# A change to a kernel

A Trainium2 kernel in Tile for eight cores. Each change is traced through the code before it is run; then its result is given, and at the end why.

## The inputs

From the reference program:

~~~python
kernel_name = 'mk_adaln_d1_jaxref_r8_888ff4'
~~~

The reference program's inputs, by name, type and shape, before any split over the cores:

~~~text
L0_attn_x: bfloat16 [1, 2048, 256]
L0_attn_rms_w: bfloat16 [256]
L0_attn_wq: bfloat16 [256, 256]
L0_attn_wk: bfloat16 [256, 64]
L0_attn_wv: bfloat16 [256, 64]
L0_attn_wo: bfloat16 [256, 256]
L0_ffn_gate_weight: bfloat16 [16, 256]
L0_ffn_e_score_correction_bias: bfloat16 [16]
L0_ffn_gate_w: bfloat16 [16, 128, 256]
L0_ffn_up_w: bfloat16 [16, 128, 256]
L0_ffn_down_w: bfloat16 [16, 256, 128]
L0_ffn_sh_gate_w: bfloat16 [256, 256]
L0_ffn_sh_up_w: bfloat16 [256, 256]
L0_ffn_sh_down_w: bfloat16 [256, 256]
L0_c: bfloat16 [1, 256]
L0_wmod: bfloat16 [256, 1536]
~~~

## The kernel

This version passes the check below. Parts that the changes do not touch are left out, as marked.

~~~python
import ml_dtypes
import numpy as np
import concourse.bass as bass
from concourse import mybir
A = mybir.AluOpType
F = mybir.ActivationFunctionType
X = mybir.AxisListType.X
BF = mybir.dt.bfloat16
F32 = mybir.dt.float32
HF = mybir.dt.float16
AX8 = ("core_a", "core_b", "hbm")
NEG = -1e30
def input_shard_spec():
    return {
        "L0_ffn_gate_w": (AX8, None, None),
        "L0_ffn_up_w": (AX8, None, None),
        "L0_ffn_down_w": (AX8, None, None),
        "L0_ffn_sh_gate_w": (AX8, None),
        "L0_ffn_sh_up_w": (AX8, None),
        "L0_ffn_sh_down_w": (AX8, None),
    }
def _tables():
# ... lines 23 to 28 left out
    for c in range(8):
# ... lines 30 to 33 left out
        rope[c, :, 0:256] = np.tile(q, (4, 1))
        rope[c, :, 256:576] = np.tile(cos, (8, 1))
        rope[c, :, 576:896] = np.tile(np.concatenate([sin, -sin], 0), (4, 1))
        jj = np.arange(96)[None, :]
        for v in range(3):
# ... lines 39 to 41 left out
            mask[c, :, 96 * v : 96 * v + 96] = np.tile(np.where(ok, 0.0, NEG), (4, 1))
        j = np.arange(128)[None, :]
        for v in range(2):
            for t in range(2):
# ... lines 46 to 50 left out
                mask[c, :, o : o + 128] = np.tile(np.where(ok, 0.0, NEG), (4, 1))
    ident = np.eye(128, dtype=np.float32)
    onehot = np.tile(np.eye(32, dtype=np.float32), (4, 4))
# ... lines 54 to 56 left out
def kernel(tc, ins, outs):
    nc = tc.nc
    S, V, G, T, SP = nc.scalar, nc.vector, nc.gpsimd, nc.tensor, nc.sync
# ... lines 60 to 69 left out
    ):
        def bank(name, dt=F32):
            return ps.tile([128, 512 if dt == F32 else 1024], dt, name=name, tag="bk")
        def sbt(shape, dt, name):
            return sb.tile(shape, dt, name=name)
# ... lines 75 to 83 left out
        gs8 = sbt([128, 2, 8], F32, "gs8")
# ... lines 85 to 91 left out
        crt = sbt([128, 2], BF, "crt")
        rmt = sbt([128, 2], BF, "rmt")
        gwn = sbt([32, 128], BF, "gwn")
        wmod = sbt([128, 2, 1536], BF, "wmod")
        wm_d = ins["L0_wmod"].rearrange("(c p) n -> p c n", p=128)
        natg = sbt([128, 2, 256], BF, "natg")
        natu = sbt([128, 2, 256], BF, "natu")
# ... lines 99 to 103 left out
        wo = sbt([128, 2, 256], BF, "wo")
        rope = sbt([128, 896], HF, "rope")
        mask = sbt([128, 800], BF, "mask")
        biasb = sbt([128, 16], BF, "biasb")
        S.dma_start(out=wmod[:, :, 0:512], in_=wm_d[:, :, 0:512])
        S.dma_start(out=crt[:], in_=ins["L0_c"].rearrange("o (c p) -> p (o c)", p=128))
        S.dma_start(out=const[:], in_=const_d[:])
        S.dma_start(out=rmt[:], in_=ins["L0_attn_rms_w"].rearrange("(c p) -> p c", p=128))
        SP.dma_start(out=xt[:], in_=x_d[bass.ds(pid * 256, 256), :].rearrange("(t p) f -> p t f", p=128))
        SP.dma_start(out=xh[0:64, :], in_=x_d[bass.ds(((pid + 7) % 8) * 256 + 192, 64), :])
        SP.dma_start(out=wkb[:], in_=ins["L0_attn_wk"].rearrange("(c p) n -> p c n", p=128))
        SP.dma_start(out=wq[:], in_=ins["L0_attn_wq"].rearrange("(c p) n -> p c n", p=128))
        SP.dma_start(out=rope[:], in_=rope_d[bass.ds(pid, 1)].rearrange("o p w -> (o p) w"))
        SP.dma_start(out=wvb[:], in_=ins["L0_attn_wv"].rearrange("(c p) n -> p c n", p=128))
        SP.dma_start(out=natg[:], in_=ins["L0_ffn_gate_w"].rearrange("n f h -> f n h"))
        SP.dma_start(out=natu[:], in_=ins["L0_ffn_up_w"].rearrange("n f h -> f n h"))
        SP.dma_start(out=wmod[:, :, 512:1536], in_=wm_d[:, :, 512:1536])
        SP.dma_start(out=mask[:], in_=mask_d[bass.ds(pid, 1)].rearrange("o p w -> (o p) w"))
        SP.dma_start(out=nats[0:32, :], in_=ins["L0_ffn_sh_gate_w"][:])
        SP.dma_start(out=nats[32:64, :], in_=ins["L0_ffn_sh_up_w"][:])
        SP.dma_start(out=nats[64:96, :], in_=ins["L0_ffn_sh_down_w"][:])
        SP.dma_start(out=natd[:], in_=ins["L0_ffn_down_w"].rearrange("n (c p) f -> p n c f", p=128))
        SP.dma_start(out=wo[:], in_=ins["L0_attn_wo"].rearrange("(c p) n -> p c n", p=128))
        SP.dma_start(out=gwn[:], in_=ins["L0_ffn_gate_weight"].rearrange("n (c p) -> (n c) p", p=128))
        SP.dma_start(
            out=biasb[:], in_=ins["L0_ffn_e_score_correction_bias"][:].partition_broadcast(128)
        )
        ident = const[:, 0:128]
        idh = sbt([128, 128], HF, "idh")
        V.tensor_copy(out=idh[:], in_=ident)
        onehot = const[:, 128:256]
        wpkA = sbt([128, 1216], BF, "wpkA")
        wpkB = sbt([128, 512], BF, "wpkB")
        wallA = sbt([128, 8, 1216], BF, "wallA")
        wallB = sbt([128, 8, 512], BF, "wallB")
        fin = [sbt([128, 256], BF, f"fin{t}") for t in range(2)]
# ... lines 140 to 142 left out
            shared_outs=[wallA[:], wallB[:], every[0][:], every[1][:]],
            sems=4,
        ) as cc, tc.manual_schedule(
            engines={mybir.EngineType.PE, mybir.EngineType.Activation}
        ):
            wps = bank("wps")
            def spin(k, n=256):
                for _ in range(k):
                    T.matmul(wps[:, 0:n], lhsT=warm[:, 0:128], rhs=warm[:, 0:n], start=True, stop=True)
            spin(6)
            ec = sbt([128, 2], F32, "ec")
            S.activation(out=ec[:], in_=crt[:], func=F.Exp, scale=-1.0)
            V.tensor_scalar(out=ec[:], in0=ec[:], scalar1=1.0, scalar2=None, op0=A.add)
            V.reciprocal(out=ec[:], in_=ec[:])
            cs = sbt([128, 2], HF, "cs")
            V.tensor_tensor(out=cs[:], in0=ec[:], in1=crt[:], op=A.mult)
            modp = bank("modp")
            for k, j in enumerate((0, 1, 2, 3)):
                for c in range(2):
                    T.matmul(modp[:, k : k + 1], lhsT=wmod[:, c, j * 128 : j * 128 + 128], rhs=cs[:, c : c + 1], start=c == 0, stop=c == 1)
            moda = sbt([128, 2, 2], F32, "moda")
            modr = sbt([128, 2, 2], F32, "modr")
            V.tensor_copy(out=moda[:, 0, :], in_=modp[:, 0:2])
            V.tensor_scalar(out=moda[:, 1, :], in0=modp[:, 2:4], scalar1=1.0, scalar2=None, op0=A.add)
            V.tensor_tensor(out=modr[:], in0=moda[:], in1=rmt[:].unsqueeze(1).broadcast_to([128, 2, 2]), op=A.mult)
            st = sbt([128, 3, 6], F32, "st")
            mv = sbt([128, 3, 2], F32, "mv")
            for k, src in enumerate((xt[:, 0, :], xt[:, 1, :], xh[:])):
                V.bn_stats(out=st[:, k, :], in_=src)
                V.bn_aggr(out=mv[:, k, :], in_=st[:, k, :])
            rstd = sbt([128, 3], F32, "rstd")
            S.activation(out=rstd[:], in_=mv[:, :, 1], func=F.Ln, bias=epsln[:, 0:1])
            S.activation(out=rstd[:], in_=rstd[:], func=F.Exp, scale=-0.5)
            xc = sbt([128, 3, 256], HF, "xc")
            dg = sbt([128, 3, 128], HF, "dg")
            for k, src in enumerate((xt[:, 0, :], xt[:, 1, :], xh[:])):
                V.tensor_scalar(out=xc[:, k, :], in0=src, scalar1=mv[:, k, 0:1], scalar2=None, op0=A.subtract)
            for k in range(3):
                V.tensor_scalar(out=dg[:, k, :], in0=ident, scalar1=rstd[:, k : k + 1], scalar2=None, op0=A.mult)
            wqA = sbt([128, 4, 2, 4, 2, 16], HF, "wqA")
            wkA = sbt([128, 2, 2, 4, 2, 16], HF, "wkA")
# ... lines 184 to 190 left out
            wqd = wqA[:].rearrange("p r c g s d -> p s r (c g) d")
            G.tensor_copy(out=wqd[:, 0], in_=wqs)
            V.tensor_copy(out=wqd[:, 1], in_=wqs)
            spin(4)
            zT = [bank(f"zT{c}") for c in range(2)]
            for c in range(2):
                cc_ = slice(c * 128, c * 128 + 128)
                T.matmul(zT[c][:, 64:192], lhsT=xc[:, 0, cc_], rhs=dg[:, 0, :], start=True, stop=True)
                T.matmul(zT[c][:, 192:320], lhsT=xc[:, 1, cc_], rhs=dg[:, 1, :], start=True, stop=True)
                T.matmul(zT[c][:, 0:64], lhsT=xc[0:64, 2, cc_], rhs=dg[0:64, 2, 0:64], start=True, stop=True)
            hT = sbt([128, 2, 320], HF, "hT")
            sq = sbt([128, 2, 320], BF, "sq")
            for c in range(2):
                S.activation(out=sq[:, c, :], in_=zT[c][:, 0:320], func=F.Square, scale=moda[:, 1, c : c + 1], bias=moda[:, 0, c : c + 1])
                V.tensor_scalar(out=hT[:, c, :], in0=zT[c][:, 0:320], scalar1=modr[:, 1, c : c + 1], scalar2=modr[:, 0, c : c + 1], op0=A.mult, op1=A.add)
            kps = [bank("kA"), bank("kB")]
            qps = [bank("q0"), bank("q1")]
            msp = bank("msp")
            def kmm(s):
                for c in range(2):
                    T.matmul(kps[s][:, 0:320], lhsT=wkA[:, s, c].rearrange("p g u d -> p (g u d)"), rhs=hT[:, c, :], start=c == 0, stop=c == 1)
            kmm(0)
            kmm(1)
            for c in range(2):
                T.matmul(msp[:, 0:320], lhsT=onesm[:], rhs=sq[:, c, :], start=c == 0, stop=c == 1)
            for r in (2, 3, 0, 1):
                for c in range(2):
                    T.matmul(qps[r // 2][:, (r % 2) * 256 : (r % 2) * 256 + 256], lhsT=wqA[:, r, c].rearrange("p g s d -> p (g s d)"), rhs=hT[:, c, 64:320], start=c == 0, stop=c == 1)
            vps = bank("vp")
            for b in range(4):
                for c in range(2):
                    T.matmul(vps[:, 256 + b : 257 + b], lhsT=sq[:, c, 64 * b : 64 * b + 128], rhs=onesm[:, 0:1], start=c == 0, stop=c == 1)
            for b in range(4):
                for c in range(2):
                    T.matmul(vps[:, b * 64 : b * 64 + 64], lhsT=hT[:, c, 64 * b : 64 * b + 128], rhs=wvb[:, c, :], start=c == 0, stop=c == 1)
            lnms = sbt([128, 320], F32, "lnms")
            rs2 = sbt([128, 320], HF, "rs2")
            S.activation(out=lnms[:], in_=msp[:, 0:320], func=F.Ln, bias=epsln[:, 1:2])
            S.activation(out=rs2[:], in_=lnms[:], func=F.Exp, scale=-0.5)
# ... lines 230 to 252 left out
                out=vaug[:, :, :, 0:16], in0=vps[:, 0:256].rearrange("p (b g d) -> p b g d", b=4, g=4),
                in1=rs2c[:].unsqueeze(2).unsqueeze(3).broadcast_to([128, 4, 4, 16]), op=A.mult,
            )
            modq = bank("modq")
            for k in range(8):
                for c in range(2):
                    T.matmul(modq[:, k : k + 1], lhsT=wmod[:, c, (4 + k) * 128 : (5 + k) * 128], rhs=cs[:, c : c + 1], start=c == 0, stop=c == 1)
            modb = sbt([128, 8], F32, "modb")
            S.copy(out=modb[:], in_=modq[:, 0:8])
            modc = modb[:].rearrange("p (a b) -> p a b", a=4)[:, 0::3]
# ... lines 263 to 273 left out
            for c in range(2):
                G.tensor_scalar(out=natdg[:, :, c, :], in0=natd[:, :, c, :], scalar1=gcol[:, 1, c : c + 1], scalar2=None, op0=A.mult)
            G.tensor_scalar(out=cbp[:], in0=modb[:, 4:6], scalar1=1.0, scalar2=None, op0=A.add)
            pw0, pws = bank("pw0", BF), bank("pws", BF)
            for n in range(2):
                for c in range(2):
                    T.transpose(pw0[:, (n * 2 + c) * 128 : (n * 2 + c + 1) * 128], natg[:, n, c * 128 : c * 128 + 128], ident)
            for n in range(2):
                for c in range(2):
                    o = 512 + (n * 2 + c) * 128
                    T.transpose(pw0[:, o : o + 128], natu[:, n, c * 128 : c * 128 + 128], ident)
            for c in range(2):
                T.transpose(pws[:, c * 96 : c * 96 + 96], nats[0:96, c * 128 : c * 128 + 128], const[0:96, 0:96])
            T.transpose(pws[:, 256:288], gwn[:], const[0:32, 0:32])
# ... lines 288 to 292 left out
            gbc = sbt([128, 512], F32, "gbc")
            woG = sbt([128, 2, 256], HF, "woG")
            wincB = []
            def pack_down():
                gab = bank("gab")
                for k in range(4):
                    T.matmul(gab[:, k * 128 : k * 128 + 128], lhsT=gch[:, k // 2, k % 2 : k % 2 + 1].broadcast_to([128, 128]), rhs=idh[:], start=True, stop=True)
                pw1 = bank("pw1", BF)
                for n in range(2):
                    for c in range(2):
                        o = (n * 2 + c) * 128
                        T.transpose(pw1[:, o : o + 128], natdg[:, n, c, :], ident)
                S.copy(out=gbc[:], in_=gab[:])
                S.copy(out=wpkB[:], in_=pw1[:, 0:512])
                G.tensor_tensor(out=woG[:], in0=wo[:], in1=gbc[:, 0:256].unsqueeze(1).broadcast_to([128, 2, 256]), op=A.mult)
                wincB.append(cc.remote_dma_broadcast_einops(wallB[:], wpkB[:], remote_sem=cc.sems[3], repeat="R p f -> S p R f"))
            negm = sbt([128, 8, 4], BF, "negm")
            def max_pass(t, gg):
                mb = {g: bank(f"mx{t}{g}") for g in gg}
                for ci in range(4):
                    c32 = 4 * t + ci
                    v = min(c32, 2)
                    for g in gg:
                        rows = slice(32 * g, 32 * g + 32)
                        T.matmul(
                            mb[g][:, ci * 96 : ci * 96 + 96],
                            lhsT=qhat[rows, c32].rearrange("p r q -> p (r q)"),
                            rhs=khat[rows, 32 * c32 : 32 * c32 + 96],
                            start=ci == 0, stop=False, skip_group_check=True, tile_position=(32 * g, 0),
                        )
                    for g in gg:
                        rows = slice(32 * g, 32 * g + 32)
                        T.matmul(
                            mb[g][:, ci * 96 : ci * 96 + 96],
                            lhsT=onehot[rows, :], rhs=mask[rows, 96 * v : 96 * v + 96],
                            start=False, stop=True, skip_group_check=True, tile_position=(32 * g, 0),
                        )
                for g in gg:
                    V.tensor_reduce(out=negm[:, 4 * t : 4 * t + 4, g], in_=mb[g][:, 0:384].rearrange("p (c k) -> p c k", c=4), axis=X, op=A.max, negate=True)
# ... lines 332 to 355 left out
            def sub_exp(t, g):
                for cj in range(2):
                    for u in range(2):
                        c32 = 4 * t + 2 * cj + u
                        T.matmul(
                            sp[t, g][:, cj * 256 : cj * 256 + 256].rearrange("p (r u q) -> p u r q", u=2, q=32)[:, u],
                            lhsT=negm[:, c32, g : g + 1].broadcast_to([128, 128]), rhs=ident,
                            start=False, stop=True, skip_group_check=True,
                        )
                pts[t, g] = wk.tile([128, 2, 4, 64], HF, name=f"pt{g}", bufs=2)
                S.activation(out=pts[t, g][:].rearrange("p c r q -> p (c r q)"), in_=sp[t, g][:], func=F.Exp)
            x2 = {}
            def pv(t):
                pvb = bank(f"pv{t}")
                for g in range(4):
                    for r in range(4):
                        for cj in range(2):
                            T.matmul(
                                pvb[64 * cj : 64 * cj + 64, (g * 4 + r) * 17 : (g * 4 + r) * 17 + 17],
                                lhsT=pts[t, g][:, cj, r, :], rhs=vaug[:, 2 * t + cj, g, :],
                                start=True, stop=True, skip_group_check=True, tile_position=(0, 64 * cj),
                            )
                pvv = pvb[:, 0:272].rearrange("p (h d) -> p h d", d=17)
                rden = wk.tile([128, 16], F32, name="rden", bufs=2)
                V.reciprocal(out=rden[:], in_=pvv[:, :, 16])
                at = wk.tile([128, 16, 16], HF, name="at", bufs=2)
                V.tensor_tensor(out=at[:], in0=pvv[:, :, 0:16], in1=rden[:].unsqueeze(2).broadcast_to([128, 16, 16]), op=A.mult)
                return at
            def attn_tr(t, at):
                atf = at[:].rearrange("p h d -> p (h d)")
                atp = bank(f"atp{t}", HF)
                for c in range(2):
                    T.transpose(atp[:, c * 128 : c * 128 + 128], atf[:, c * 128 : c * 128 + 128], idh[:])
                aT = wk.tile([128, 2, 128], HF, name="aT", bufs=2)
                V.tensor_copy(out=aT[:].rearrange("p c q -> p (c q)"), in_=atp[:, 0:256])
                return aT
            def attn_out(t, aT):
                op = x2[t] = bank(f"x2_{t}")
                T.matmul(op[:, 0:256], lhsT=ident, rhs=xt[:, t, :], start=True, stop=False, skip_group_check=True)
                for c in range(2):
                    T.matmul(op[:, 0:256], lhsT=aT[:, c, :], rhs=woG[:, c, :], start=False, stop=c == 1, skip_group_check=True)
            h2T = [sbt([128, 2, 128], HF, f"h2T{t}") for t in range(2)]
            def ln2_stats(t):
                xx = x2[t][:, 0:256]
                st2 = wk.tile([128, 6], F32, name="st2", bufs=2)
                mv2 = wk.tile([128, 2], F32, name="mv2", bufs=2)
                V.bn_stats(out=st2[:], in_=xx)
                V.bn_aggr(out=mv2[:], in_=st2[:])
                r2 = wk.tile([128, 1], F32, name="r2", bufs=2)
                S.activation(out=r2[:], in_=mv2[:, 1:2], func=F.Ln, bias=epsln[:, 0:1])
                S.activation(out=r2[:], in_=r2[:], func=F.Exp, scale=-0.5)
                x2c = wk.tile([128, 256], HF, name="x2c", bufs=2)
                V.tensor_scalar(out=x2c[:], in0=xx, scalar1=mv2[:, 0:1], scalar2=None, op0=A.subtract)
                dg2 = wk.tile([128, 128], HF, name="dg2", bufs=2)
                V.tensor_scalar(out=dg2[:], in0=ident, scalar1=r2[:], scalar2=None, op0=A.mult)
                return x2c, dg2
            def ln2_apply(t, x2c, dg2):
                z2p = bank(f"z2p{t}")
                for c in range(2):
                    T.matmul(z2p[:, c * 128 : c * 128 + 128], lhsT=x2c[:, c * 128 : c * 128 + 128], rhs=dg2[:], start=True, stop=True)
                V.tensor_scalar(out=h2T[t][:, 0, :], in0=z2p[:, 0:128], scalar1=cbp[:, 0:1], scalar2=modb[:, 2:3], op0=A.mult, op1=A.add)
                S.activation(out=h2T[t][:, 1, :], in_=z2p[:, 128:256], func=F.Identity, scale=cbp[:, 1:2], bias=modb[:, 3:4])
            sc = sbt([128, 2, 16], F32, "sc")
            sfc = sbt([128, 2, 16], F32, "sfc")
# ... lines 420 to 434 left out
            wT = [sbt([128, 128], BF, f"wT{t}") for t in range(2)]
            def logits(t):
                for c in range(2):
                    T.matmul(x2[t][:, 256:272], lhsT=h2T[t][:, c, :], rhs=gwT[:, c, :], start=False, stop=c == 1, skip_group_check=True)
            def router(t):
                S.activation(out=sc[:, t, :], in_=x2[t][:, 256:272], func=F.Tanh, scale=0.5)
                V.tensor_scalar(out=sc[:, t, :], in0=sc[:, t, :], scalar1=0.5, scalar2=0.5, op0=A.mult, op1=A.add)
                V.tensor_tensor(out=sfc[:, t, :], in0=sc[:, t, :], in1=biasb[:], op=A.add)
                pr = sfc[:, t, :].rearrange("p (g a e) -> p (g a) e", g=4, a=2)
                V.tensor_tensor(out=mx[:, t, :], in0=pr[:, :, 0], in1=pr[:, :, 1], op=A.max)
                V.tensor_tensor(out=sm[:, t, :], in0=pr[:, :, 0], in1=pr[:, :, 1], op=A.add)
                mxv = mx[:, t, :].rearrange("p (g a) -> p g a", a=2)
                smv = sm[:, t, :].rearrange("p (g a) -> p g a", a=2)
                V.tensor_tensor(out=g1[:, t, :], in0=mxv[:, :, 0], in1=mxv[:, :, 1], op=A.add)
                V.tensor_tensor(out=g2[:, t, :], in0=smv[:, :, 0], in1=smv[:, :, 1], op=A.max)
                V.tensor_tensor(out=gs8[:, t, 0:4], in0=g1[:, t, :], in1=g2[:, t, :], op=A.max)
                V.max(out=top[:, t, :], in_=gs8[:, t, :])
                V.tensor_scalar(out=pen[:, t, :], in0=gs8[:, t, 0:4], scalar1=top[:, t, 1:2], scalar2=NEG, op0=A.is_lt, op1=A.mult)
                V.tensor_tensor(
                    out=msk[:, t, :].rearrange("p (g e) -> p g e", g=4), in0=sfc[:, t, :].rearrange("p (g e) -> p g e", g=4),
                    in1=pen[:, t, :].unsqueeze(2).broadcast_to([128, 4, 4]), op=A.add,
                )
                V.max(out=t4[:, t, :], in_=msk[:, t, :])
                V.scalar_tensor_tensor(out=sel[:, t, :], in0=msk[:, t, :], scalar=t4[:, t, 3:4], in1=sc[:, t, :], op0=A.is_ge, op1=A.mult, accum_out=den[:, t : t + 1])
                V.tensor_scalar(out=den[:, t : t + 1], in0=den[:, t : t + 1], scalar1=1e-20, scalar2=None, op0=A.add)
                V.reciprocal(out=den[:, t : t + 1], in_=den[:, t : t + 1])
                V.tensor_scalar(
                    out=wgp[:, t, :, 0:16], in0=sel[:, t, :].unsqueeze(1).broadcast_to([128, 4, 16]),
                    scalar1=den[:, t : t + 1], scalar2=2.5, op0=A.mult, op1=A.mult,
                )
            def w_transposed(t):
                wtp = bank(f"wtp{t}", BF)
                T.transpose(wtp[:, 0:128], wgp[:, t].rearrange("p j n -> p (j n)"), ident)
                V.tensor_copy(out=wT[t][:], in_=wtp[:, 0:128])
            def w_broadcast(t, h):
                wb = [bank(f"wb{t}{h}{j}") for j in range(2)]
                for i in range(4):
                    for j in range(2):
                        n = 8 * h + 2 * i + j
                        rows = slice(32 * j, 32 * j + 32)
                        T.matmul(wb[j][:, i * 128 : i * 128 + 128], lhsT=onehot[rows, n : n + 1].broadcast_to([32, 128]), rhs=wT[t][rows, :], start=True, stop=True, skip_group_check=True, tile_position=(32 * j, 0))
                for j in range(2):
                    S.copy(out=wbs[t][:, 8 * h + j : 8 * h + 8 : 2, :], in_=wb[j][:].rearrange("p (i t) -> p i t", i=4))
            shw = sbt([128, 2, 2, 256], BF, "shw")
            dsh = sbt([128, 2, 256], BF, "dsh")
            NP = 9
            def wslice(p, kind, e, c):
                if p == 0:
                    return shw[:, kind, c, 128 * e : 128 * e + 128]
                o = kind * 512 + (e * 2 + c) * 128
                return wallA[:, p - 1, o : o + 128]
            def dslice(p, e):
                if p == 0:
                    return dsh[:, e, :]
                return wallB[:, p - 1, e * 256 : e * 256 + 256]
            act = [sbt([128, NP, 256], BF, f"act{t}") for t in range(2)]
            acw = [sbt([128, NP, 256], BF, f"acw{t}") for t in range(2)]
            gu = {}
            def gate_up(t, p):
                bk = gu[t, p] = bank(f"gu{t}{p}")
                for kind in range(2):
                    for e in range(2):
                        o = (2 * kind + e) * 128
                        for c in range(2):
                            T.matmul(bk[:, o : o + 128], lhsT=wslice(p, kind, e, c), rhs=h2T[t][:, c, :], start=c == 0, stop=c == 1)
            def glu(t, p):
                s_ = wk.tile([128, 256], BF, name="s_")
                S.activation(out=s_[:], in_=gu[t, p][:, 0:256], func=F.Silu)
                V.tensor_tensor(out=act[t][:, p, :], in0=gu[t, p][:, 256:512], in1=s_[:], op=A.mult)
            def weigh(t, p):
                eng = G if p % 3 == 1 else V
                eng.tensor_tensor(out=acw[t][:, p, :], in0=act[t][:, p, :], in1=wbs[t][:, 2 * p - 2 : 2 * p, :].rearrange("p n t -> p (n t)"), op=A.mult)
            def down(t, p):
                a = act[t] if p == 0 else acw[t]
                for e in range(2):
                    T.matmul(x2[t][:, 0:256], lhsT=a[:, p, e * 128 : e * 128 + 128], rhs=dslice(p, e), start=False, stop=e == 1, skip_group_check=True)
            incs = []
            def send(t):
                (S.copy if t == 0 else V.tensor_copy)(out=fin[t][:], in_=x2[t][:, 0:256])
                incs.append(cc.remote_dma_broadcast_einops(every[t][:], fin[t][:], remote_sem=cc.sems[1 + t], repeat="R p f -> S p R f"))
            max_pass(0, range(4))
            score_t(0, (0, 1))
            pack_down()
            sub_exp(0, 0)
            sub_exp(0, 1)
            score_t(0, (2, 3))
            max_pass(1, (0, 1))
            sub_exp(0, 2)
            sub_exp(0, 3)
            max_pass(1, (2, 3))
            score_t(1, (0, 1))
            sub_exp(1, 0)
            sub_exp(1, 1)
            at0 = pv(0)
            score_t(1, (2, 3))
            sub_exp(1, 2)
            sub_exp(1, 3)
            aT0 = attn_tr(0, at0)
            attn_out(0, aT0)
            at1 = pv(1)
            l0 = ln2_stats(0)
            aT1 = attn_tr(1, at1)
            ln2_apply(0, *l0)
            attn_out(1, aT1)
            logits(0)
            l1 = ln2_stats(1)
            cc.wait_inc(cc.sems[0], wincA, acquire=[wallA[:]])
            for c in range(2):
                G.tensor_copy(
# ... lines 544 to 548 left out
                    out=dsh[:, e, :].rearrange("p (r f) -> p r f", r=8), in0=wallA[:, :, 1024 + e * 96 + 64 : 1024 + e * 96 + 96],
                    in1=gbc[:, 256:512].rearrange("p (r f) -> p r f", r=8), op=A.mult,
                )
            order = (1, 2, 3, 0, 4, 5, 6, 7, 8)
            for p in order[:2]:
                gate_up(0, p)
            ln2_apply(1, *l1)
            S.preload_act_table_set("silu_and_others")
            for p in order[2:4]:
                gate_up(0, p)
            logits(1)
            router(0)
            for p in order[:2]:
                glu(0, p)
            w_transposed(0)
            w_broadcast(0, 0)
            for p in order[2:4]:
                glu(0, p)
            router(1)
            gate_up(0, order[4])
            w_broadcast(0, 1)
            cc.wait_inc(cc.sems[3], wincB[0], acquire=[wallB[:]])
            gate_up(0, order[5])
            w_transposed(1)
            units = [(0, p) for p in order[4:]] + [(1, p) for p in order]
            made = 2
            ready = [(0, p) for p in order[:4]]
            for k in range(len(units)):
                if made < len(units):
                    gate_up(*units[made])
                    made += 1
                glu(*units[k])
                ready.append(units[k])
                if k == 3:
                    w_broadcast(1, 0)
                if k == 5:
                    w_broadcast(1, 1)
                for _ in range(2 if len(ready) > 2 else 1):
                    if ready and k >= 1:
                        t, p = ready.pop(0)
                        if p:
                            weigh(t, p)
                        down(t, p)
                        if (t, p) == (0, order[-1]):
                            send(0)
            for t, p in ready:
                if p:
                    weigh(t, p)
                down(t, p)
            send(1)
            for t in range(2):
                cc.wait_inc(cc.sems[1 + t], incs[t], acquire=[every[t][:]])
# ... lines 601 to 603 left out
~~~

## The check

Each version is built for the chip and then run in the instruction-level simulator with its race detector on. The run must end, and the outputs must be finite and agree with the reference within bounds. A version can fail by a data race, a semaphore race, a deadlock, NaN or inf, wrong values, a read of memory that it has not written, or a refusal by the build. The simulator fills memory that was never written with NaN and refuses most reads of bytes that still belong to an earlier tile. Tile gives a tile its slot at its first write; tiles of one tag take their slots in the order in which the code first writes them, while other ready work may be reordered; a deadlock over slots is found when the kernel is built.

## Change 1, to the kernel above

~~~diff
--- before.py
+++ after.py
@@ -108,9 +108,9 @@
         S.dma_start(out=wmod[:, :, 0:512], in_=wm_d[:, :, 0:512])
         S.dma_start(out=crt[:], in_=ins["L0_c"].rearrange("o (c p) -> p (o c)", p=128))
         S.dma_start(out=const[:], in_=const_d[:])
-        S.dma_start(out=rmt[:], in_=ins["L0_attn_rms_w"].rearrange("(c p) -> p c", p=128))
         SP.dma_start(out=xt[:], in_=x_d[bass.ds(pid * 256, 256), :].rearrange("(t p) f -> p t f", p=128))
         SP.dma_start(out=xh[0:64, :], in_=x_d[bass.ds(((pid + 7) % 8) * 256 + 192, 64), :])
+        SP.dma_start(out=rmt[:], in_=ins["L0_attn_rms_w"].rearrange("(c p) -> p c", p=128))
         SP.dma_start(out=wkb[:], in_=ins["L0_attn_wk"].rearrange("(c p) n -> p c n", p=128))
         SP.dma_start(out=wq[:], in_=ins["L0_attn_wq"].rearrange("(c p) n -> p c n", p=128))
         SP.dma_start(out=rope[:], in_=rope_d[bass.ds(pid, 1)].rearrange("o p w -> (o p) w"))
@@ -130,7 +130,7 @@
         )
         ident = const[:, 0:128]
         idh = sbt([128, 128], HF, "idh")
-        V.tensor_copy(out=idh[:], in_=ident)
+        G.tensor_copy(out=idh[:], in_=ident)
         onehot = const[:, 128:256]
         wpkA = sbt([128, 1216], BF, "wpkA")
         wpkB = sbt([128, 512], BF, "wpkB")
@@ -143,32 +143,30 @@
             shared_outs=[wallA[:], wallB[:], every[0][:], every[1][:]],
             sems=4,
         ) as cc, tc.manual_schedule(
-            engines={mybir.EngineType.PE, mybir.EngineType.Activation}
+            engines={mybir.EngineType.PE, mybir.EngineType.Activation, mybir.EngineType.DVE}
         ):
             wps = bank("wps")
             def spin(k, n=256):
                 for _ in range(k):
                     T.matmul(wps[:, 0:n], lhsT=warm[:, 0:128], rhs=warm[:, 0:n], start=True, stop=True)
-            spin(6)
+            spin(11)
             ec = sbt([128, 2], F32, "ec")
+            cs = sbt([128, 2], HF, "cs")
             S.activation(out=ec[:], in_=crt[:], func=F.Exp, scale=-1.0)
-            V.tensor_scalar(out=ec[:], in0=ec[:], scalar1=1.0, scalar2=None, op0=A.add)
-            V.reciprocal(out=ec[:], in_=ec[:])
-            cs = sbt([128, 2], HF, "cs")
-            V.tensor_tensor(out=cs[:], in0=ec[:], in1=crt[:], op=A.mult)
+            S.activation(out=ec[:], in_=ec[:], func=F.Ln, bias=1.0)
+            S.activation(out=ec[:], in_=ec[:], func=F.Exp, scale=-1.0)
+            for c in range(2):
+                S.mul(cs[:, c : c + 1], crt[:, c : c + 1], ec[:, c : c + 1])
             modp = bank("modp")
             for k, j in enumerate((0, 1, 2, 3)):
                 for c in range(2):
                     T.matmul(modp[:, k : k + 1], lhsT=wmod[:, c, j * 128 : j * 128 + 128], rhs=cs[:, c : c + 1], start=c == 0, stop=c == 1)
-            moda = sbt([128, 2, 2], F32, "moda")
-            modr = sbt([128, 2, 2], F32, "modr")
-            V.tensor_copy(out=moda[:, 0, :], in_=modp[:, 0:2])
-            V.tensor_scalar(out=moda[:, 1, :], in0=modp[:, 2:4], scalar1=1.0, scalar2=None, op0=A.add)
-            V.tensor_tensor(out=modr[:], in0=moda[:], in1=rmt[:].unsqueeze(1).broadcast_to([128, 2, 2]), op=A.mult)
+            spin(6)
             st = sbt([128, 3, 6], F32, "st")
             mv = sbt([128, 3, 2], F32, "mv")
             for k, src in enumerate((xt[:, 0, :], xt[:, 1, :], xh[:])):
                 V.bn_stats(out=st[:, k, :], in_=src)
+            for k in range(3):
                 V.bn_aggr(out=mv[:, k, :], in_=st[:, k, :])
             rstd = sbt([128, 3], F32, "rstd")
             S.activation(out=rstd[:], in_=mv[:, :, 1], func=F.Ln, bias=epsln[:, 0:1])
@@ -177,6 +175,11 @@
             dg = sbt([128, 3, 128], HF, "dg")
             for k, src in enumerate((xt[:, 0, :], xt[:, 1, :], xh[:])):
                 V.tensor_scalar(out=xc[:, k, :], in0=src, scalar1=mv[:, k, 0:1], scalar2=None, op0=A.subtract)
+            moda = sbt([128, 2, 2], F32, "moda")
+            modr = sbt([128, 2, 2], F32, "modr")
+            V.tensor_copy(out=moda[:, 0, :], in_=modp[:, 0:2])
+            V.tensor_scalar(out=moda[:, 1, :], in0=modp[:, 2:4], scalar1=1.0, scalar2=None, op0=A.add)
+            V.tensor_tensor(out=modr[:], in0=moda[:], in1=rmt[:].unsqueeze(1).broadcast_to([128, 2, 2]), op=A.mult)
             for k in range(3):
                 V.tensor_scalar(out=dg[:, k, :], in0=ident, scalar1=rstd[:, k : k + 1], scalar2=None, op0=A.mult)
             wqA = sbt([128, 4, 2, 4, 2, 16], HF, "wqA")
@@ -191,13 +194,20 @@
             wqd = wqA[:].rearrange("p r c g s d -> p s r (c g) d")
             G.tensor_copy(out=wqd[:, 0], in_=wqs)
             V.tensor_copy(out=wqd[:, 1], in_=wqs)
-            spin(4)
-            zT = [bank(f"zT{c}") for c in range(2)]
+            zT = [bank(f"zT{c}", HF) for c in range(2)]
             for c in range(2):
                 cc_ = slice(c * 128, c * 128 + 128)
                 T.matmul(zT[c][:, 64:192], lhsT=xc[:, 0, cc_], rhs=dg[:, 0, :], start=True, stop=True)
                 T.matmul(zT[c][:, 192:320], lhsT=xc[:, 1, cc_], rhs=dg[:, 1, :], start=True, stop=True)
                 T.matmul(zT[c][:, 0:64], lhsT=xc[0:64, 2, cc_], rhs=dg[0:64, 2, 0:64], start=True, stop=True)
+            pw0 = bank("pw0", BF)
+            for n in range(2):
+                for c in range(2):
+                    T.transpose(pw0[:, (n * 2 + c) * 128 : (n * 2 + c + 1) * 128], natg[:, n, c * 128 : c * 128 + 128], ident)
+            for n in range(2):
+                for c in range(2):
+                    o = 512 + (n * 2 + c) * 128
+                    T.transpose(pw0[:, o : o + 128], natu[:, n, c * 128 : c * 128 + 128], ident)
             hT = sbt([128, 2, 320], HF, "hT")
             sq = sbt([128, 2, 320], BF, "sq")
             for c in range(2):
@@ -206,16 +216,21 @@
             kps = [bank("kA"), bank("kB")]
             qps = [bank("q0"), bank("q1")]
             msp = bank("msp")
-            def kmm(s):
-                for c in range(2):
-                    T.matmul(kps[s][:, 0:320], lhsT=wkA[:, s, c].rearrange("p g u d -> p (g u d)"), rhs=hT[:, c, :], start=c == 0, stop=c == 1)
-            kmm(0)
-            kmm(1)
+            def kmm(s, c):
+                T.matmul(kps[s][:, 0:320], lhsT=wkA[:, s, c].rearrange("p g u d -> p (g u d)"), rhs=hT[:, c, :], start=c == 0, stop=c == 1)
+            def qmm(r):
+                for c in range(2):
+                    T.matmul(qps[r // 2][:, (r % 2) * 256 : (r % 2) * 256 + 256], lhsT=wqA[:, r, c].rearrange("p g s d -> p (g s d)"), rhs=hT[:, c, 64:320], start=c == 0, stop=c == 1)
+            kmm(0, 0)
+            kmm(1, 0)
             for c in range(2):
                 T.matmul(msp[:, 0:320], lhsT=onesm[:], rhs=sq[:, c, :], start=c == 0, stop=c == 1)
-            for r in (2, 3, 0, 1):
-                for c in range(2):
-                    T.matmul(qps[r // 2][:, (r % 2) * 256 : (r % 2) * 256 + 256], lhsT=wqA[:, r, c].rearrange("p g s d -> p (g s d)"), rhs=hT[:, c, 64:320], start=c == 0, stop=c == 1)
+            kmm(0, 1)
+            kmm(1, 1)
+            qmm(2)
+            qmm(3)
+            qmm(0)
+            qmm(1)
             vps = bank("vp")
             for b in range(4):
                 for c in range(2):
@@ -223,6 +238,10 @@
             for b in range(4):
                 for c in range(2):
                     T.matmul(vps[:, b * 64 : b * 64 + 64], lhsT=hT[:, c, 64 * b : 64 * b + 128], rhs=wvb[:, c, :], start=c == 0, stop=c == 1)
+            modq = bank("modq")
+            for k in range(8):
+                for c in range(2):
+                    T.matmul(modq[:, k : k + 1], lhsT=wmod[:, c, (4 + k) * 128 : (5 + k) * 128], rhs=cs[:, c : c + 1], start=c == 0, stop=c == 1)
             lnms = sbt([128, 320], F32, "lnms")
             rs2 = sbt([128, 320], HF, "rs2")
             S.activation(out=lnms[:], in_=msp[:, 0:320], func=F.Ln, bias=epsln[:, 1:2])
@@ -253,10 +272,6 @@
                 out=vaug[:, :, :, 0:16], in0=vps[:, 0:256].rearrange("p (b g d) -> p b g d", b=4, g=4),
                 in1=rs2c[:].unsqueeze(2).unsqueeze(3).broadcast_to([128, 4, 4, 16]), op=A.mult,
             )
-            modq = bank("modq")
-            for k in range(8):
-                for c in range(2):
-                    T.matmul(modq[:, k : k + 1], lhsT=wmod[:, c, (4 + k) * 128 : (5 + k) * 128], rhs=cs[:, c : c + 1], start=c == 0, stop=c == 1)
             modb = sbt([128, 8], F32, "modb")
             S.copy(out=modb[:], in_=modq[:, 0:8])
             modc = modb[:].rearrange("p (a b) -> p a b", a=4)[:, 0::3]
@@ -274,14 +289,7 @@
             for c in range(2):
                 G.tensor_scalar(out=natdg[:, :, c, :], in0=natd[:, :, c, :], scalar1=gcol[:, 1, c : c + 1], scalar2=None, op0=A.mult)
             G.tensor_scalar(out=cbp[:], in0=modb[:, 4:6], scalar1=1.0, scalar2=None, op0=A.add)
-            pw0, pws = bank("pw0", BF), bank("pws", BF)
-            for n in range(2):
-                for c in range(2):
-                    T.transpose(pw0[:, (n * 2 + c) * 128 : (n * 2 + c + 1) * 128], natg[:, n, c * 128 : c * 128 + 128], ident)
-            for n in range(2):
-                for c in range(2):
-                    o = 512 + (n * 2 + c) * 128
-                    T.transpose(pw0[:, o : o + 128], natu[:, n, c * 128 : c * 128 + 128], ident)
+            pws = bank("pws", BF)
             for c in range(2):
                 T.transpose(pws[:, c * 96 : c * 96 + 96], nats[0:96, c * 128 : c * 128 + 128], const[0:96, 0:96])
             T.transpose(pws[:, 256:288], gwn[:], const[0:32, 0:32])
@@ -293,18 +301,19 @@
             gbc = sbt([128, 512], F32, "gbc")
             woG = sbt([128, 2, 256], HF, "woG")
             wincB = []
-            def pack_down():
+            def gate_rows():
                 gab = bank("gab")
                 for k in range(4):
                     T.matmul(gab[:, k * 128 : k * 128 + 128], lhsT=gch[:, k // 2, k % 2 : k % 2 + 1].broadcast_to([128, 128]), rhs=idh[:], start=True, stop=True)
+                S.copy(out=gbc[:], in_=gab[:])
+                G.tensor_tensor(out=woG[:], in0=wo[:], in1=gbc[:, 0:256].unsqueeze(1).broadcast_to([128, 2, 256]), op=A.mult)
+            def pack_down():
                 pw1 = bank("pw1", BF)
                 for n in range(2):
                     for c in range(2):
                         o = (n * 2 + c) * 128
                         T.transpose(pw1[:, o : o + 128], natdg[:, n, c, :], ident)
-                S.copy(out=gbc[:], in_=gab[:])
                 S.copy(out=wpkB[:], in_=pw1[:, 0:512])
-                G.tensor_tensor(out=woG[:], in0=wo[:], in1=gbc[:, 0:256].unsqueeze(1).broadcast_to([128, 2, 256]), op=A.mult)
                 wincB.append(cc.remote_dma_broadcast_einops(wallB[:], wpkB[:], remote_sem=cc.sems[3], repeat="R p f -> S p R f"))
             negm = sbt([128, 8, 4], BF, "negm")
             def max_pass(t, gg):
@@ -375,6 +384,8 @@
                                 lhsT=pts[t, g][:, cj, r, :], rhs=vaug[:, 2 * t + cj, g, :],
                                 start=True, stop=True, skip_group_check=True, tile_position=(0, 64 * cj),
                             )
+                return pvb
+            def pv_norm(t, pvb):
                 pvv = pvb[:, 0:272].rearrange("p (h d) -> p h d", d=17)
                 rden = wk.tile([128, 16], F32, name="rden", bufs=2)
                 V.reciprocal(out=rden[:], in_=pvv[:, :, 16])
@@ -395,7 +406,7 @@
                 for c in range(2):
                     T.matmul(op[:, 0:256], lhsT=aT[:, c, :], rhs=woG[:, c, :], start=False, stop=c == 1, skip_group_check=True)
             h2T = [sbt([128, 2, 128], HF, f"h2T{t}") for t in range(2)]
-            def ln2_stats(t):
+            def ln2_a(t):
                 xx = x2[t][:, 0:256]
                 st2 = wk.tile([128, 6], F32, name="st2", bufs=2)
                 mv2 = wk.tile([128, 2], F32, name="mv2", bufs=2)
@@ -404,15 +415,19 @@
                 r2 = wk.tile([128, 1], F32, name="r2", bufs=2)
                 S.activation(out=r2[:], in_=mv2[:, 1:2], func=F.Ln, bias=epsln[:, 0:1])
                 S.activation(out=r2[:], in_=r2[:], func=F.Exp, scale=-0.5)
+                return mv2, r2
+            def ln2_c(t, mv2):
                 x2c = wk.tile([128, 256], HF, name="x2c", bufs=2)
-                V.tensor_scalar(out=x2c[:], in0=xx, scalar1=mv2[:, 0:1], scalar2=None, op0=A.subtract)
+                V.tensor_scalar(out=x2c[:], in0=x2[t][:, 0:256], scalar1=mv2[:, 0:1], scalar2=None, op0=A.subtract)
+                return x2c
+            def ln2_d(t, x2c, r2):
                 dg2 = wk.tile([128, 128], HF, name="dg2", bufs=2)
                 V.tensor_scalar(out=dg2[:], in0=ident, scalar1=r2[:], scalar2=None, op0=A.mult)
-                return x2c, dg2
-            def ln2_apply(t, x2c, dg2):
-                z2p = bank(f"z2p{t}")
+                z2p = bank(f"z2p{t}", HF)
                 for c in range(2):
                     T.matmul(z2p[:, c * 128 : c * 128 + 128], lhsT=x2c[:, c * 128 : c * 128 + 128], rhs=dg2[:], start=True, stop=True)
+                return z2p
+            def ln2_h(t, z2p):
                 V.tensor_scalar(out=h2T[t][:, 0, :], in0=z2p[:, 0:128], scalar1=cbp[:, 0:1], scalar2=modb[:, 2:3], op0=A.mult, op1=A.add)
                 S.activation(out=h2T[t][:, 1, :], in_=z2p[:, 128:256], func=F.Identity, scale=cbp[:, 1:2], bias=modb[:, 3:4])
             sc = sbt([128, 2, 16], F32, "sc")
@@ -436,32 +451,33 @@
             def logits(t):
                 for c in range(2):
                     T.matmul(x2[t][:, 256:272], lhsT=h2T[t][:, c, :], rhs=gwT[:, c, :], start=False, stop=c == 1, skip_group_check=True)
-            def router(t):
-                S.activation(out=sc[:, t, :], in_=x2[t][:, 256:272], func=F.Tanh, scale=0.5)
-                V.tensor_scalar(out=sc[:, t, :], in0=sc[:, t, :], scalar1=0.5, scalar2=0.5, op0=A.mult, op1=A.add)
-                V.tensor_tensor(out=sfc[:, t, :], in0=sc[:, t, :], in1=biasb[:], op=A.add)
+            def router(t, exp):
+                ops = []
+                if exp:
+                    S.activation(out=sc[:, t, :], in_=x2[t][:, 256:272], func=F.Exp, scale=-1.0)
+                    ops.append(lambda: V.tensor_scalar(out=sc[:, t, :], in0=sc[:, t, :], scalar1=1.0, scalar2=None, op0=A.add))
+                    ops.append(lambda: V.reciprocal(out=sc[:, t, :], in_=sc[:, t, :]))
+                else:
+                    S.activation(out=sc[:, t, :], in_=x2[t][:, 256:272], func=F.Tanh, scale=0.5)
+                    ops.append(lambda: V.tensor_scalar(out=sc[:, t, :], in0=sc[:, t, :], scalar1=0.5, scalar2=0.5, op0=A.mult, op1=A.add))
+                ops.append(lambda: V.tensor_tensor(out=sfc[:, t, :], in0=sc[:, t, :], in1=biasb[:], op=A.add))
                 pr = sfc[:, t, :].rearrange("p (g a e) -> p (g a) e", g=4, a=2)
-                V.tensor_tensor(out=mx[:, t, :], in0=pr[:, :, 0], in1=pr[:, :, 1], op=A.max)
-                V.tensor_tensor(out=sm[:, t, :], in0=pr[:, :, 0], in1=pr[:, :, 1], op=A.add)
+                ops.append(lambda: V.tensor_tensor(out=mx[:, t, :], in0=pr[:, :, 0], in1=pr[:, :, 1], op=A.max))
+                ops.append(lambda: V.tensor_tensor(out=sm[:, t, :], in0=pr[:, :, 0], in1=pr[:, :, 1], op=A.add))
                 mxv = mx[:, t, :].rearrange("p (g a) -> p g a", a=2)
                 smv = sm[:, t, :].rearrange("p (g a) -> p g a", a=2)
-                V.tensor_tensor(out=g1[:, t, :], in0=mxv[:, :, 0], in1=mxv[:, :, 1], op=A.add)
-                V.tensor_tensor(out=g2[:, t, :], in0=smv[:, :, 0], in1=smv[:, :, 1], op=A.max)
-                V.tensor_tensor(out=gs8[:, t, 0:4], in0=g1[:, t, :], in1=g2[:, t, :], op=A.max)
-                V.max(out=top[:, t, :], in_=gs8[:, t, :])
-                V.tensor_scalar(out=pen[:, t, :], in0=gs8[:, t, 0:4], scalar1=top[:, t, 1:2], scalar2=NEG, op0=A.is_lt, op1=A.mult)
-                V.tensor_tensor(
-                    out=msk[:, t, :].rearrange("p (g e) -> p g e", g=4), in0=sfc[:, t, :].rearrange("p (g e) -> p g e", g=4),
-                    in1=pen[:, t, :].unsqueeze(2).broadcast_to([128, 4, 4]), op=A.add,
-                )
-                V.max(out=t4[:, t, :], in_=msk[:, t, :])
-                V.scalar_tensor_tensor(out=sel[:, t, :], in0=msk[:, t, :], scalar=t4[:, t, 3:4], in1=sc[:, t, :], op0=A.is_ge, op1=A.mult, accum_out=den[:, t : t + 1])
-                V.tensor_scalar(out=den[:, t : t + 1], in0=den[:, t : t + 1], scalar1=1e-20, scalar2=None, op0=A.add)
-                V.reciprocal(out=den[:, t : t + 1], in_=den[:, t : t + 1])
-                V.tensor_scalar(
-                    out=wgp[:, t, :, 0:16], in0=sel[:, t, :].unsqueeze(1).broadcast_to([128, 4, 16]),
-                    scalar1=den[:, t : t + 1], scalar2=2.5, op0=A.mult, op1=A.mult,
-                )
+                ops.append(lambda: V.tensor_tensor(out=g1[:, t, :], in0=mxv[:, :, 0], in1=mxv[:, :, 1], op=A.add))
+                ops.append(lambda: V.tensor_tensor(out=g2[:, t, :], in0=smv[:, :, 0], in1=smv[:, :, 1], op=A.max))
+                ops.append(lambda: V.tensor_tensor(out=gs8[:, t, 0:4], in0=g1[:, t, :], in1=g2[:, t, :], op=A.max))
+                ops.append(lambda: V.max(out=top[:, t, :], in_=gs8[:, t, :]))
+                ops.append(lambda: V.tensor_scalar(out=pen[:, t, :], in0=gs8[:, t, 0:4], scalar1=top[:, t, 1:2], scalar2=NEG, op0=A.is_lt, op1=A.mult))
+                ops.append(lambda: V.tensor_tensor( out=msk[:, t, :].rearrange("p (g e) -> p g e", g=4), in0=sfc[:, t, :].rearrange("p (g e) -> p g e", g=4), in1=pen[:, t, :].unsqueeze(2).broadcast_to([128, 4, 4]), op=A.add, ))
+                ops.append(lambda: V.max(out=t4[:, t, :], in_=msk[:, t, :]))
+                ops.append(lambda: V.scalar_tensor_tensor(out=sel[:, t, :], in0=msk[:, t, :], scalar=t4[:, t, 3:4], in1=sc[:, t, :], op0=A.is_ge, op1=A.mult, accum_out=den[:, t : t + 1]))
+                ops.append(lambda: V.tensor_scalar(out=den[:, t : t + 1], in0=den[:, t : t + 1], scalar1=1e-20, scalar2=None, op0=A.add))
+                ops.append(lambda: V.reciprocal(out=den[:, t : t + 1], in_=den[:, t : t + 1]))
+                ops.append(lambda: V.tensor_scalar( out=wgp[:, t, :, 0:16], in0=sel[:, t, :].unsqueeze(1).broadcast_to([128, 4, 16]), scalar1=den[:, t : t + 1], scalar2=2.5, op0=A.mult, op1=A.mult, ))
+                return ops
             def w_transposed(t):
                 wtp = bank(f"wtp{t}", BF)
                 T.transpose(wtp[:, 0:128], wgp[:, t].rearrange("p j n -> p (j n)"), ident)
@@ -502,7 +518,7 @@
                 S.activation(out=s_[:], in_=gu[t, p][:, 0:256], func=F.Silu)
                 V.tensor_tensor(out=act[t][:, p, :], in0=gu[t, p][:, 256:512], in1=s_[:], op=A.mult)
             def weigh(t, p):
-                eng = G if p % 3 == 1 else V
+                eng = G if p in ((1, 4, 7) if t == 0 else (1, 4)) else V
                 eng.tensor_tensor(out=acw[t][:, p, :], in0=act[t][:, p, :], in1=wbs[t][:, 2 * p - 2 : 2 * p, :].rearrange("p n t -> p (n t)"), op=A.mult)
             def down(t, p):
                 a = act[t] if p == 0 else acw[t]
@@ -510,11 +526,11 @@
                     T.matmul(x2[t][:, 0:256], lhsT=a[:, p, e * 128 : e * 128 + 128], rhs=dslice(p, e), start=False, stop=e == 1, skip_group_check=True)
             incs = []
             def send(t):
-                (S.copy if t == 0 else V.tensor_copy)(out=fin[t][:], in_=x2[t][:, 0:256])
+                S.copy(out=fin[t][:], in_=x2[t][:, 0:256])
                 incs.append(cc.remote_dma_broadcast_einops(every[t][:], fin[t][:], remote_sem=cc.sems[1 + t], repeat="R p f -> S p R f"))
             max_pass(0, range(4))
             score_t(0, (0, 1))
-            pack_down()
+            gate_rows()
             sub_exp(0, 0)
             sub_exp(0, 1)
             score_t(0, (2, 3))
@@ -522,22 +538,34 @@
             sub_exp(0, 2)
             sub_exp(0, 3)
             max_pass(1, (2, 3))
+            pack_down()
             score_t(1, (0, 1))
             sub_exp(1, 0)
+            score_t(1, (2, 3))
             sub_exp(1, 1)
-            at0 = pv(0)
-            score_t(1, (2, 3))
             sub_exp(1, 2)
+            pv0 = pv(0)
             sub_exp(1, 3)
+            at0 = pv_norm(0, pv0)
             aT0 = attn_tr(0, at0)
             attn_out(0, aT0)
-            at1 = pv(1)
-            l0 = ln2_stats(0)
+            pv1 = pv(1)
+            mv_0, r_0 = ln2_a(0)
+            at1 = pv_norm(1, pv1)
+            x2c0 = ln2_c(0, mv_0)
             aT1 = attn_tr(1, at1)
-            ln2_apply(0, *l0)
             attn_out(1, aT1)
+            z2p0 = ln2_d(0, x2c0, r_0)
+            mv_1, r_1 = ln2_a(1)
+            ln2_h(0, z2p0)
+            x2c1 = ln2_c(1, mv_1)
             logits(0)
-            l1 = ln2_stats(1)
+            z2p1 = ln2_d(1, x2c1, r_1)
+            R0 = router(0, True)
+            S.preload_act_table_set("silu_and_others")
+            R0.pop(0)()
+            R0.pop(0)()
+            ln2_h(1, z2p1)
             cc.wait_inc(cc.sems[0], wincA, acquire=[wallA[:]])
             for c in range(2):
                 G.tensor_copy(
@@ -549,52 +577,57 @@
                     out=dsh[:, e, :].rearrange("p (r f) -> p r f", r=8), in0=wallA[:, :, 1024 + e * 96 + 64 : 1024 + e * 96 + 96],
                     in1=gbc[:, 256:512].rearrange("p (r f) -> p r f", r=8), op=A.mult,
                 )
-            order = (1, 2, 3, 0, 4, 5, 6, 7, 8)
-            for p in order[:2]:
-                gate_up(0, p)
-            ln2_apply(1, *l1)
-            S.preload_act_table_set("silu_and_others")
-            for p in order[2:4]:
-                gate_up(0, p)
+            U = [(0, p) for p in range(NP)] + [(1, p) for p in range(NP)]
+            for k in range(3):
+                gate_up(*U[k])
             logits(1)
-            router(0)
-            for p in order[:2]:
-                glu(0, p)
-            w_transposed(0)
-            w_broadcast(0, 0)
-            for p in order[2:4]:
-                glu(0, p)
-            router(1)
-            gate_up(0, order[4])
-            w_broadcast(0, 1)
+            for _ in range(6):
+                R0.pop(0)()
+            gate_up(*U[3])
             cc.wait_inc(cc.sems[3], wincB[0], acquire=[wallB[:]])
-            gate_up(0, order[5])
-            w_transposed(1)
-            units = [(0, p) for p in order[4:]] + [(1, p) for p in order]
-            made = 2
-            ready = [(0, p) for p in order[:4]]
-            for k in range(len(units)):
-                if made < len(units):
-                    gate_up(*units[made])
-                    made += 1
-                glu(*units[k])
-                ready.append(units[k])
+            R1 = []
+            wq_, dq_ = [], []
+            for k in range(len(U)):
+                glu(*U[k])
+                if k + 4 < len(U):
+                    gate_up(*U[k + 4])
+                (wq_ if U[k][1] else dq_).append(U[k])
+                if k == 1:
+                    R1 = router(1, False)
+                for _ in range(3 if k < 2 else 9):
+                    if R0:
+                        R0.pop(0)()
+                if k == 2:
+                    w_transposed(0)
                 if k == 3:
+                    w_broadcast(0, 0)
+                if k == 4:
+                    w_broadcast(0, 1)
+                if k >= 4:
+                    for _ in range(3):
+                        if R1:
+                            R1.pop(0)()
+                if k == 9:
+                    w_transposed(1)
+                if k == 10:
                     w_broadcast(1, 0)
-                if k == 5:
+                if k == 11:
                     w_broadcast(1, 1)
-                for _ in range(2 if len(ready) > 2 else 1):
-                    if ready and k >= 1:
-                        t, p = ready.pop(0)
-                        if p:
-                            weigh(t, p)
-                        down(t, p)
-                        if (t, p) == (0, order[-1]):
-                            send(0)
-            for t, p in ready:
-                if p:
-                    weigh(t, p)
-                down(t, p)
+                for _ in range(2):
+                    if wq_ and (k >= 12 or (k >= 5 and wq_[0][0] == 0)):
+                        weigh(*wq_[0])
+                        dq_.append(wq_.pop(0))
+                while len(dq_) > 2 and k >= 5:
+                    u = dq_.pop(0)
+                    down(*u)
+                    if u == (0, NP - 1):
+                        send(0)
+            while wq_ or dq_:
+                if wq_:
+                    weigh(*wq_[0])
+                    dq_.append(wq_.pop(0))
+                u = dq_.pop(0)
+                down(*u)
             send(1)
             for t in range(2):
                 cc.wait_inc(cc.sems[1 + t], incs[t], acquire=[every[t][:]])
~~~

### Trace

1. The diff in order.
 - `rmt` load moves from the S queue to the SP queue; the `idh` copy moves from V to G.
 - DVE joins `manual_schedule`.
 - `spin(6)` becomes 11, and `spin(6)` is added after `modp`. `cs` is now made by ScalarE alone (Exp, Ln with `bias=1.0`, Exp, `S.mul`).
 - `moda`/`modr` move after `xc`; the `bn_aggr` calls are split from the `bn_stats` calls.
 - `zT` and later `z2p` become HF banks. `pw0` transposes and `modq` matmuls move earlier; `kmm` is split by c.
 - `pack_down` splits into `gate_rows` and `pack_down`; `pv` and the `ln2` helpers are split; `router` returns a list of lambdas.
 - `weigh`, `send` and the whole unit loop are rewritten.

2. Does any consumer of `cs` meet bad numbers? `ec = exp(-c)`, then `ln(ec + 1)`, then `exp(-ln(1+e))`, which equals 1/(1+exp(-c)). `S.mul(cs[:, c : c + 1], crt[...], ec[:, c : c + 1])` multiplies by a per-partition [128,1] scale, a form that ACTIVATE takes. Both `cs` columns are written before `modp` reads them. `bias=1.0` is an immediate, and the Trainium skill's ScalarE page allows scale and bias as immediates. How the builder represents it is not printed. The values are the same sigmoid.

3. `modr` reads `rmt`, whose DMA still precedes it in the code, so only the queue differs. `moda` is still written in full: half 0 from `modp[:, 0:2]`, half 1 from `modp[:, 2:4]`. Its first readers are the `sq` and `hT` lines after `zT`, which still come later. `bn_aggr` k reads `st[:, k, :]`, and all three were written by the loop before it. These close.

4. Are the HF banks legal? `bank(f"zT{c}", HF)` is 1024 × 2 bytes = 2 KiB, one bank. The matmuls write columns 64:192, 192:320 and 0:64, each with `start=True, stop=True`, so nothing is accumulated in fp16. Each later `start` clears bits but not data. `dg` is diagonal, so each output is one product and fp16 costs about 2^-11 relative error. The readers are ScalarE and VectorE, and PSUM reads of any dtype are allowed.
 The Trainium skill's PSUM page says that TensorE writes fp32 on trn2 except for transposes, which write the input dtype. These are matmuls by a diagonal, not calls of `T.transpose`. Whether this builder refuses an fp16 matmul output is not shown in the printed lines; it stays open as the main risk. The same holds for `z2p`.

5. Do open groups share a bank? `kmm(0,0)`, `kmm(1,0)`, `msp`, `kmm(0,1)`, `kmm(1,1)` interleave, but kA, kB and msp are separate tiles of 2 KiB, so no `first_mm` clears another group's bits. `modq` finishes each column's c=0,1 pair before the next column starts.

6. Slots of `bk`, taking eight banks. First writes run wps, modp, zT0, zT1, pw0, kA, kB, msp: eight. Then q1 (from `qmm(2)`) can follow wps, which has no printed use after the second spin. q0 can follow modp, released by `moda`, which DVE issues before anything that needs q0. vp and modq follow zT0 and zT1, released by the `sq` and `hT` readers, which need no later PE work. pws needs a ninth-or-later slot, and the score and norm readers of kA, kB and msp are in part left out; their order is kept, and pw0's evacuation does not depend on pws. No cycle is visible.

7. Attention slots. The four `max_pass(0)` banks end at their `tensor_reduce`. The two sp banks plus gab follow. Around `score_t(1,(2,3))`, live are sp(1,1), the two new ones and perhaps pw1 or sp(1,0), well below eight. `pv(0)` is written before `sub_exp(1, 3)`; its V readers follow and wait only on PE. `pts[1, 3]` exists before `pv(1)` reads it. `score_t` itself is partly left out.

8. New names. `woG` comes from `gate_rows`, before `attn_out(0, aT0)`. `gbc` is whole before `dsh`. `wincB[0]` is appended by `pack_down` before its wait. `mv2` and `r2` have two buffers for two t's. `ln2_c` reads `x2[t]` 0:256 after `attn_out`; `logits` writes 256:272 of that bank under `start=False`. The bits there were cleared by the identity matmul with `start=True`, so c=0 overwrites and c=1 adds.

9. Router counts. With `exp`, the list has add, reciprocal, sfc, mx, sm, g1, g2, gs8, top, pen, msk, t4, sel, den add, reciprocal and wgp: 16. Two pops, then six, leave 8; k=0 and k=1 take 3 each, and k=2 takes the last 2 before `w_transposed(0)`. R1 has 15; three at each of k=4..8 empties it before `w_transposed(1)` at k=9. Lambdas bind `router`'s own t and views, so the outer loop cannot change them. R0's Exp comes before the preload of the silu set; R1 uses Tanh, as before.

10. Loop order.
 - k=0: `glu(U[0])`, `gate_up(U[4])`; `(0,0)` goes to `dq_`.
 - k=5: `wq_` holds 1..5; 1 and 2 are weighed, and both `wbs[0]` halves were issued at k=3 and 4. `dq_` is 0,1,2, and unit 0 goes down.
 - k=8: 7 and 8 are weighed, leaving 7, 8 in `dq_`.
 - k=9: `(1,0)` joins and 7 goes down.
 - k=12: `(1,1)` and `(1,2)` are weighed, after `w_broadcast(1, …)` at 10 and 11; `dq_` has four, so `(0,8)` goes down, then `send(0)`.
 All nine t=0 downs precede that send, and incs[0] is t=0. The drain loop appends before it pops, so the pop is never from an empty list.

11. Slots in that loop: x2_0 and x2_1 hold two, four gu tiles are ahead, and wtp or two wb make at most eight. At k=3, `glu(3)` is already issued, leaving gu 4..7, x2 and two wb: 2+4+2 = 8. At k=4, `gate_up(8)` can follow gu4's readers, and the next wb pair follows the S copies of the former pair. For these slots PE waits on earlier ACT and DVE work, so no cycle appears. `wallA` and `wallB` are waited on before the first gate_up with p≥1 and before the first down.

12. Weighing it: ordering, slots, counts and first writes close. The riskiest new access is the matmul into `zT` and `z2p` as HF; `start=True, stop=True` on each removes accumulation, but acceptance by the build rests on unseen rules. Should it fail, a refusal at `zT` would be met first. The forecast is a pass, with that reservation.

Verdict before the run: it passes the check (chance of passing: 68 in 100).

### Result

The version was refused by the build.

~~~text
AssertionError: matmul output must be fp32 out.dtype=float16
~~~

## Trying a fix

Step 4 found this fault: the message's float16 is the HF dtype that change 1 gave to `zT`, whose tiles ordinary `T.matmul` calls write. `z2p` has the same slip. Both need F32 banks; `atp`, `pw0`, `pws`, `pw1` and `wtp` are written by `T.transpose`.

~~~diff
--- before.py
+++ after.py
@@ -195,5 +195,5 @@
             G.tensor_copy(out=wqd[:, 0], in_=wqs)
             V.tensor_copy(out=wqd[:, 1], in_=wqs)
-            zT = [bank(f"zT{c}", HF) for c in range(2)]
+            zT = [bank(f"zT{c}") for c in range(2)]
             for c in range(2):
                 cc_ = slice(c * 128, c * 128 + 128)
@@ -424,5 +424,5 @@
                 dg2 = wk.tile([128, 128], HF, name="dg2", bufs=2)
                 V.tensor_scalar(out=dg2[:], in0=ident, scalar1=r2[:], scalar2=None, op0=A.mult)
-                z2p = bank(f"z2p{t}", HF)
+                z2p = bank(f"z2p{t}")
                 for c in range(2):
                     T.matmul(z2p[:, c * 128 : c * 128 + 128], lhsT=x2c[:, c * 128 : c * 128 + 128], rhs=dg2[:], start=True, stop=True)
~~~

Both tiles return to the default F32, so every printed matmul output is fp32. The 320 columns of `zT` take 1280 bytes and the 256 of `z2p` take 1024, each within the same 2 KiB bank, and the slot count stays at eight. The slices and readers need no change. What remains is what the refusal could have hidden: the new DVE order, the immediate `bias=1.0`, and a slot cycle through left-out lines. A pass is likely. Chance of passing: 82 in 100.

The patched version passed the check.

The run confirms that with `zT` and `z2p` in fp32 the whole patched version passes the check; it was not run on a chip. The patch cures the fault and adds no order; it gives up the 16-bit dtype that change 1 gave to `zT` and `z2p`. No run tested the `z2p` hunk alone. The fp32 dtype of the `sp` tiles, which the forecast counts among the printed outputs, rests on left-out lines.

## Why change 1 failed

The rule that decides the case is the one that the Trainium skill's PSUM page gives: on trn2 TensorE writes fp32, and transposes alone keep the input dtype. Multiplying by the diagonal `dg` or `dg2` does not make a call a transpose. Before the change the `bank` default, F32, protected both lines. The HF operands `xc`, `dg`, `x2c` and `dg2` are allowed and stay.

On a chip. The build refuses this version, so no program exists and nothing reaches a chip.

The trace in hindsight. Step 4 went wrong in what it concluded. It cited the PSUM page's rule, noted that "These are matmuls by a diagonal, not calls of `T.transpose`", and then left the refusal open as "not shown in the printed lines". The cited rule and the printed calls already settled it, and the precision argument does not bear on legality. Step 12 then forecast a pass over an unclosed step. The unchanged code was a further sign: its 16-bit banks receive `T.transpose`, while the banks whose creation is printed and that `T.matmul` writes use the F32 default.

Step 3 errs in naming the `sq` and `hT` lines as the first readers of `moda`: the `modr` line reads it first, directly after it is written, and `hT` reads `modr`. That slip does not bear on this result. Step 4 was right that `z2p` shares the fault.

To carry over. When a change gives a PSUM tile a 16-bit dtype, look at each TensorE call that writes it: on trn2 only a transpose among those calls may write it, and a matmul by a diagonal or identity is still a matmul with fp32 output.
